# Length of the shared slot schedule and the drain of the last batch in the cross-attention plus mixture-of-experts kernel

A Trainium2 kernel in raw Bass, reviewed for correctness before it was run.

## The reference

~~~python
import numpy as np
import jax
import jax.numpy as jnp
def _softmax(x, axis=-1):
    return jax.nn.softmax(x, axis=axis)
def _gelu(x):
    return jax.nn.gelu(x, approximate=True)
def _silu(x):
    return jax.nn.silu(x)
def _sigmoid(x):
    return jax.nn.sigmoid(x)
def _layernorm(x, axis=-1, eps=1e-05):
    m = jnp.mean(x, axis=axis, keepdims=True)
    v = jnp.var(x, axis=axis, keepdims=True)
    return (x - m) / jnp.sqrt(v + eps)
def _scatter_add(tgt, idx, src, axis=0):
    return tgt.at[idx].add(src)
def _segment_sum(src, seg, n):
    return jax.ops.segment_sum(src, seg, n)
kernel_name = 'mk_xattn_ffn_d1_seqx_r8_a19e84'
def setup_inputs(seed: int=0):
    np.random.seed(seed)
    _w = jnp.asarray
    def _rec_inputs():
        import jax
        import jax.numpy as jnp
        _rk = jax.random.key(seed)
        x = -0.0002928 + 1 * jax.random.normal(jax.random.fold_in(_rk, 1), (4, 512, 128), jnp.float32)
        _lenS = 512 - jax.random.randint(jax.random.fold_in(_rk, 7), (4,), 0, max(1, 512 // 4) + 1, jnp.int32)
        _lenS2 = 32 - jax.random.randint(jax.random.fold_in(_rk, 8), (4,), 0, max(1, 32 // 4) + 1, jnp.int32)
        _ctx_1024P = jax.random.normal(jax.random.fold_in(_rk, 11), (4, 16, 128), jnp.float32)
        _ctx_1024c = jax.random.dirichlet(jax.random.fold_in(_rk, 511), 0.3 * jnp.ones((16,), jnp.float32), (4, 32))
        _ctx_1024t = jnp.einsum('bsk,bkd->bsd', _ctx_1024c, _ctx_1024P)
        _ctx_1024t = _ctx_1024t * jax.lax.rsqrt(jnp.mean(jnp.square(_ctx_1024t)) + 1e-12) * 0.953939
        ctx_1024 = -1.39393e-06 + 0.999914 * (_ctx_1024t + 0.3 * jax.random.normal(jax.random.fold_in(_rk, 611), (4, 32, 128), jnp.float32))
        _validS = jnp.arange(512)[None, :] < _lenS[:, None]
        _validS2 = jnp.arange(32)[None, :] < _lenS2[:, None]
        _causal = jnp.tril(jnp.ones((512, 512), dtype=bool))
        mask_Bx1xSxS2_ff0 = jnp.where(jnp.ones((4, 1, 512, 32), dtype=bool), 0.0, -1000000000.0).astype(jnp.float32)
        return (x, ctx_1024, mask_Bx1xSxS2_ff0)
    x, ctx_1024, mask_Bx1xSxS2_ff0 = _rec_inputs()
    def _L0_xattn_setup():
        import jax, jax.numpy as jnp
        import numpy as np
        B, S, D, H = (2, 256, 128, 16)
        HD = D // H
        def _split_heads(x):
            b, s, _ = x.shape
            return x.reshape(b, s, H, HD).transpose(0, 2, 1, 3)
        key = jax.random.key(seed)
        ks = jax.random.split(key, 12)
        init = lambda k, shape: jax.random.normal(k, shape, dtype=jnp.float32) * (1.0 / np.sqrt(shape[0]))
        return {'q': jax.random.normal(ks[0], (B, S, D), dtype=jnp.float32), 'k': jax.random.normal(ks[1], (B, S, D), dtype=jnp.float32), 'v': jax.random.normal(ks[2], (B, S, D), dtype=jnp.float32), 'mask': jnp.zeros((B, 1, S, S), dtype=jnp.float32), 'Wq': init(ks[3], (D, D)), 'bq': jnp.zeros((D,), jnp.float32), 'Wk': init(ks[4], (D, D)), 'bk': jnp.zeros((D,), jnp.float32), 'Wv': init(ks[5], (D, D)), 'bv': jnp.zeros((D,), jnp.float32), 'Wo': init(ks[6], (D, D)), 'bo': jnp.zeros((D,), jnp.float32)}
    _L0_xattn_all = _L0_xattn_setup()
    _L0_xattn_in = {k: v for k, v in _L0_xattn_all.items() if k in ('Wq', 'bq', 'Wk', 'bk', 'Wv', 'bv', 'Wo', 'bo')}
    del _L0_xattn_all
    def _L0_ffn_setup():
        import jax, jax.numpy as jnp
        import numpy as np
        QMAX = 127.0
        def _quant_dequant(w):
            scale = jnp.max(jnp.abs(w), axis=-1, keepdims=True) / QMAX
            scale = jnp.maximum(scale, 1e-08)
            q = jnp.clip(jnp.round(w / scale), -QMAX, QMAX)
            return q * scale
        key = jax.random.key(seed)
        ks = jax.random.split(key, 7)
        B, S, D, F, E, NS = (2, 256, 128, 256, 8, 1)
        std = 1.0 / np.sqrt(D)
        x = jax.random.normal(ks[0], (B, S, D), dtype=jnp.float32)
        router_w = _quant_dequant(jax.random.normal(ks[1], (E, D), dtype=jnp.float32) * std)
        router_b = jnp.zeros((E,), dtype=jnp.float32)
        w_up = _quant_dequant(jax.random.normal(ks[2], (E, F, D), dtype=jnp.float32) * std)
        w_down = _quant_dequant(jax.random.normal(ks[3], (E, D, F), dtype=jnp.float32) / np.sqrt(F))
        shared_w_up = _quant_dequant(jax.random.normal(ks[4], (NS, F, D), dtype=jnp.float32) * std)
        shared_w_down = _quant_dequant(jax.random.normal(ks[5], (NS, D, F), dtype=jnp.float32) / np.sqrt(F))
        return {'x': x, 'router_w': router_w, 'router_b': router_b, 'w_up': w_up, 'w_down': w_down, 'shared_w_up': shared_w_up, 'shared_w_down': shared_w_down}
    _L0_ffn_all = _L0_ffn_setup()
    _L0_ffn_in = {k: v for k, v in _L0_ffn_all.items() if k in ('router_w', 'router_b', 'w_up', 'w_down', 'shared_w_up', 'shared_w_down')}
    del _L0_ffn_all
    return {'x': x, 'ctx_1024': ctx_1024, 'mask_Bx1xSxS2_ff0': mask_Bx1xSxS2_ff0, 'L0_xattn_Wq': _L0_xattn_in['Wq'], 'L0_xattn_bq': _L0_xattn_in['bq'], 'L0_xattn_Wk': _L0_xattn_in['Wk'], 'L0_xattn_bk': _L0_xattn_in['bk'], 'L0_xattn_Wv': _L0_xattn_in['Wv'], 'L0_xattn_bv': _L0_xattn_in['bv'], 'L0_xattn_Wo': _L0_xattn_in['Wo'], 'L0_xattn_bo': _L0_xattn_in['bo'], 'L0_ffn_router_w': _L0_ffn_in['router_w'], 'L0_ffn_router_b': _L0_ffn_in['router_b'], 'L0_ffn_w_up': _L0_ffn_in['w_up'], 'L0_ffn_w_down': _L0_ffn_in['w_down'], 'L0_ffn_shared_w_up': _L0_ffn_in['shared_w_up'], 'L0_ffn_shared_w_down': _L0_ffn_in['shared_w_down']}
def reference(x, ctx_1024, mask_Bx1xSxS2_ff0, L0_xattn_Wq, L0_xattn_bq, L0_xattn_Wk, L0_xattn_bk, L0_xattn_Wv, L0_xattn_bv, L0_xattn_Wo, L0_xattn_bo, L0_ffn_router_w, L0_ffn_router_b, L0_ffn_w_up, L0_ffn_w_down, L0_ffn_shared_w_up, L0_ffn_shared_w_down):
    import jax
    import jax.numpy as jnp
    def _L0_xattn_ref(q, k, v, mask, Wq, bq, Wk, bk, Wv, bv, Wo, bo):
        import jax, jax.numpy as jnp
        import numpy as np
        B, S, D, H = (2, 256, 128, 16)
        HD = D // H
        def _split_heads(x):
            b, s, _ = x.shape
            return x.reshape(b, s, H, HD).transpose(0, 2, 1, 3)
        qh = _split_heads(q @ Wq + bq)
        kh = _split_heads(k @ Wk + bk)
        vh = _split_heads(v @ Wv + bv)
        scores = jnp.einsum('bhqd,bhkd->bhqk', qh, kh) / jnp.sqrt(jnp.float32(D))
        scores = scores + mask * -1000000000.0
        attn = jax.nn.softmax(scores, axis=-1)
        out = jnp.einsum('bhqk,bhkd->bhqd', attn, vh)
        out = out.transpose(0, 2, 1, 3).reshape(q.shape[0], -1, D)
        return out @ Wo + bo
    def _L0_ffn_ref(x, router_w, router_b, w_up, w_down, shared_w_up, shared_w_down):
        import jax, jax.numpy as jnp
        import numpy as np
        QMAX = 127.0
        def _quant_dequant(w):
            scale = jnp.max(jnp.abs(w), axis=-1, keepdims=True) / QMAX
            scale = jnp.maximum(scale, 1e-08)
            q = jnp.clip(jnp.round(w / scale), -QMAX, QMAX)
            return q * scale
        B, S, D = x.shape
        E = router_w.shape[0]
        TOPK = 2
        xt = x.reshape(-1, D)
        logits = xt @ router_w.T + router_b
        probs = jax.nn.softmax(logits, axis=-1)
        top_vals, top_idx = jax.lax.top_k(probs, TOPK)
        top_vals = top_vals / jnp.sum(top_vals, axis=-1, keepdims=True)
        combine = jnp.sum(jax.nn.one_hot(top_idx, E, dtype=xt.dtype) * top_vals[..., None], axis=1)
        h = jnp.einsum('td,efd->tef', xt, w_up)
        y = jnp.einsum('tef,edf->ted', jax.nn.silu(h), w_down)
        out = jnp.einsum('ted,te->td', y, combine)
        hs = jnp.einsum('td,sfd->tsf', xt, shared_w_up)
        out = out + jnp.einsum('tsf,sdf->td', jax.nn.silu(hs), shared_w_down)
        return out.reshape(B, S, D)
    x = x + _L0_xattn_ref(_layernorm(x, axis=-1), ctx_1024, ctx_1024, mask_Bx1xSxS2_ff0, L0_xattn_Wq, L0_xattn_bq, L0_xattn_Wk, L0_xattn_bk, L0_xattn_Wv, L0_xattn_bv, L0_xattn_Wo, L0_xattn_bo)
    x = x + _L0_ffn_ref(_layernorm(x, axis=-1), L0_ffn_router_w, L0_ffn_router_b, L0_ffn_w_up, L0_ffn_w_down, L0_ffn_shared_w_up, L0_ffn_shared_w_down)
    return x
_drawn_inputs = setup_inputs
def setup_inputs(seed=0):
    import zlib
    import numpy as np
    out = dict(_drawn_inputs(seed))
    spreads = {'L0_xattn_bq': (0.0, 0.405),
     'L0_xattn_bk': (0.0, 0.8),
     'L0_xattn_bv': (0.0, 0.1),
     'L0_xattn_bo': (0.0, 0.1),
     'L0_ffn_router_b': (0.0, 0.1)}
    factors = {}
    for name, (base, spread) in spreads.items():
        noise = np.random.default_rng([zlib.crc32(name.encode()), seed]).standard_normal(out[name].shape)
        drawn = base * np.exp(spread * noise) if base else spread * noise
        out[name] = jnp.asarray(drawn.astype(out[name].dtype))
    for name, factor in factors.items():
        out[name] = (out[name] * factor).astype(out[name].dtype)
    return out
~~~

## The kernel before

This version deadlocked:

~~~text
DeadlockException: Deadlock detected!
simulate(): machine quiescent with 5 timeline(s) still parked — deadlock:
  core 0 I-2602: parked on SemWait { wait: SyncWait { sync_type: semaphore, id: 97, ant_name: Some("barrier_Pool_Activation_PE_DVE_SP_release"), wait_mode: sem_ge_imm, wait_value: Some(1), wait_reg: None }, receive_overhead_ns: 4 }
  core 0 I-2604: parked on SemWait { wait: SyncWait { sync_type: semaphore, id: 97, ant_name: Some("barrier_Pool_Activation_PE_DVE_SP_release"), wait_mode: sem_ge_imm, wait_value: Some(1), wait_reg: None }, receive_overhead_ns: 12 }
  core 0 I-2606: parked on SemWait { wait: SyncWait { sync_type: semaphore, id: 97, ant_name: Some("barrier_Pool_Activation_PE_DVE_SP_release"), wait_mode: sem_ge_imm, wait_value: Some(1), wait_reg: None }, receive_overhead_ns: 11 }
  core 0 I-2610: parked on SemWait { wait: SyncWait { sync_type: semaphore, id: 96, ant_name: Some("barrier_Pool_Activation_PE_DVE_SP_gather"), wait_mode: sem_ge_imm, wait_value: Some(4), wait_reg: None }, receive_overhead_ns: 8 }
  core 0 I-69: parked on SemWait { wait: SyncWait { sync_type: semaphore, id: 167, ant_name: Some("res_ready"), wait_mode: sem_ge_imm, wait_value: Some(4), wait_reg: None }, receive_overhead_ns: 0 }
  Core 0: SP is stuck at I-69 (DMACopy, kernel.py:179): res_ready (Sem167) is 3 and must be >= 4. Everything found on this core that adds to it has run; DVE I-1527 (TensorTensor, kernel.py:455) is the last in program order.
[cut]
~~~

~~~python
from contextlib import ExitStack
import numpy as np
import concourse.bass as bass
from concourse import mybir
F32 = mybir.dt.float32
F32R = mybir.dt.float32r
BF16 = mybir.dt.bfloat16
U32 = mybir.dt.uint32
ALU = mybir.AluOpType
ACT = mybir.ActivationFunctionType
AX_X = mybir.AxisListType.X
P = 128
B, S, D = 4, 512, 128
CTX = 32
H, HD = 16, 8
GH = P // CTX
NG = H // GH
NT = S // P
E, F = 8, 256
NE = E + 1
FC = F // P
NU = NE * FC
TOPK = 2
WCUT = 3
RING, LONG = 4, 6
PARTS = 3
SCALE = 1.0 / float(np.sqrt(np.float32(D)))
MASK_SCALE = -1000000000.0
LN_EPS = 1e-5
C_IDENT = 0
C_HEAD = C_IDENT + P
C_GROUP = C_HEAD + H
C_IOTA = C_GROUP + GH
C_END = C_IOTA + E
UP0 = 12
DOWN_LAG = 5
SLOTS_OF_BATCH = 2 * NE
NK = B * NE
OUT_LAG = 2 * NE + DOWN_LAG - 1
SLOTS = UP0 + SLOTS_OF_BATCH * B + DOWN_LAG
FIRST = dict(stats=0, apply=0, xt=1, xcopy=1, q=2, qhi=2, qlo=2,
             score=[3, 4, 5, 6], evac=[3, 4, 5, 6], shift=[3, 4, 5, 6], exp=[3, 4, 5, 6],
             rowsum=[4, 5, 6, 7], norm=[4, 5, 6, 7], pt=[5, 6, 7, 8],
             pv=9, ot=9, wo=10, x2=10, apply2=10, x2t=11, x2hi=11, x2lo=11,
             logit=12, top=12, tanh=12, weigh=12, turn=13, turned=13)
LATER = dict(stats=0, apply=1, xt=2, xcopy=2, q=3, qhi=3, qlo=4,
             score=[5, 6, 7, 8], evac=[6, 7, 8, 9], shift=[6, 7, 8, 9], exp=[10, 10, 10, 10],
             rowsum=[11, 11, 12, 12], norm=[12, 12, 13, 13], pt=[14, 15, 16, 17],
             pv=18, ot=18, wo=19, x2=20, apply2=21, x2t=22, x2hi=22, x2lo=22,
             logit=23, top=24, tanh=24, weigh=25, turn=26, turned=26)
def begins(b):
    return 0 if b == 0 else UP0 + SLOTS_OF_BATCH * b - 25
def due(b, slot, stage, j=None):
    at = (FIRST if b == 0 else LATER)[stage]
    return slot - begins(b) == (at if j is None else at[j])
def shape_constants():
    c = np.zeros((P, C_END), np.float32)
    p = np.arange(P)
    c[:, C_IDENT:C_HEAD] = np.eye(P, dtype=np.float32)
    c[:, C_HEAD:C_GROUP] = p[:, None] // HD == np.arange(H)[None, :]
    c[:, C_GROUP:C_IOTA] = p[:, None] // CTX == np.arange(GH)[None, :]
    c[:, C_IOTA:C_END] = np.arange(E)[None, :]
    return c
def expert_constants():
    rows = np.arange(PARTS * E)
    pick = rows[:, None] % E == np.arange(E)[None, :]
    return np.repeat(pick, P, axis=1).astype(np.float32)
def xattn_moe(nc: bass.Bass, x, ctx_t, mask, wq, bq, wk, bk, wv, bv, wo, bo,
              router_t, router_b, w_up_t, w_down_t, consts, pick_const, out):
    with ExitStack() as stack:
        def sb(name, shape, dt=F32):
            return stack.enter_context(nc.sbuf_tensor(name, shape, dt))
        def bank(name):
            return stack.enter_context(nc.psum_tensor(name, [P, S], F32))
        def sem(name):
            return stack.enter_context(nc.semaphore(name))
        cst = sb("cst", [P, C_END])
        ident = cst[:, C_IDENT:C_HEAD]
        pick32 = sb("pick32", [PARTS * E, E * P])
        pick = sb("pick", [PARTS * E, E * P], BF16)
        ident16 = sb("ident16", [P, P], BF16)
        xin = sb("xin", [P, B, NT, D])
        msk = sb("msk", [P, B, NT, CTX])
        ctxt = sb("ctxt", [D, B, CTX])
        ctxrep = sb("ctxrep", [D, B, GH, CTX])
        wq_s, wk_s, wv_s, wo_s = sb("wq_s", [D, D]), sb("wk_s", [D, D]), sb("wv_s", [D, D]), sb("wo_s", [D, D])
        bq_s, bk_s = sb("bq_s", [D, 1]), sb("bk_s", [D, 1])
        bv_s, bo_s, rb_s = sb("bv_s", [P, D]), sb("bo_s", [P, D]), sb("rb_s", [P, E])
        rt = sb("rt", [D, E])
        rt_hi, rt_lo = sb("rt_hi", [D, E], F32R), sb("rt_lo", [D, E], F32R)
        wup, wup_hi, wup_lo = (sb(n, [D, WCUT, NU * P // WCUT], t) for n, t in (("wup", F32), ("wup_hi", F32R), ("wup_lo", F32R)))
        wdn, wdn_hi, wdn_lo = (sb(n, [P, WCUT, NU * D // WCUT], t) for n, t in (("wdn", F32), ("wdn_hi", F32R), ("wdn_lo", F32R)))
        kt = sb("kt", [D, B, CTX])
        kblk = sb("kblk", [D, 2, H, CTX])
        kblk_hi, kblk_lo = sb("kblk_hi", [D, B, H * CTX], F32R), sb("kblk_lo", [D, B, H * CTX], F32R)
        vrep = sb("vrep", [P, B, D])
        vblk = sb("vblk", [P, B, D])
        minus_half = sb("minus_half", [P, NT])
        stats = sb("stats", [P, NT, 6])
        mv = sb("mv", [P, 2, NT, 2])
        vareps = sb("vareps", [P, NT])
        rstd = sb("rstd", [P, 2, NT])
        xn = sb("xn", [P, NT, D])
        xnt = sb("xnt", [D, S])
        qt_hi, qt_lo = sb("qt_hi", [D, S], F32R), sb("qt_lo", [D, S], F32R)
        score = sb("score", [P, NT, H, CTX])
        rowmax = sb("rowmax", [P, NT, H])
        prob = sb("prob", [P, NT, H, CTX])
        rowsum, rsum = sb("rowsum", [P, NT, H]), sb("rsum", [P, NT, H])
        probt = sb("probt", [P, NG, S])
        ot = sb("ot", [D, S])
        xb = sb("xb", [P, B, NT, D])
        x2 = sb("x2", [P, B, NT, D])
        xn2 = sb("xn2", [P, NT, D])
        x2t_hi, x2t_lo = sb("x2t_hi", [D, 2, S], F32R), sb("x2t_lo", [D, 2, S], F32R)
        logit = sb("logit", [P, NT, E])
        top = sb("top", [P, NT, 8])
        topi = sb("topi", [P, NT, 8], U32)
        lead = sb("lead", [P, NT])
        tanh = sb("tanh", [P, NT])
        topw = sb("topw", [P, NT, TOPK])
        hot = sb("hot", [P, TOPK, NT, E])
        comb = sb("comb", [P, NT, E])
        rest1, rest2 = sb("rest1", [P, NT, E]), sb("rest2", [P, NT, E])
        parts = sb("parts", [P, NT, PARTS, E], BF16)
        combt = sb("combt", [PARTS * E, S], BF16)
        silu = sb("silu", [P, RING, S])
        hin = sb("hin", [P, RING, S])
        hin_hi, hin_lo = sb("hin_hi", [P, LONG, S], F32R), sb("hin_lo", [P, LONG, S], F32R)
        yt = sb("yt", [D, S])
        hid = [bank("hid0"), bank("hid1")]
        yacc = bank("yacc")
        cbc = bank("cbc")
        turn_a, turn_b = bank("turn_a"), bank("turn_b")
        sc_a, sc_b = bank("sc_a"), bank("sc_b")
        in_x = [sem(f"in_x{b}") for b in range(B)]
        in_ctx, in_cst, in_wq, in_wk, in_wv, in_mask = sem("in_ctx"), sem("in_cst"), sem("in_wq"), sem("in_wk"), sem("in_wv"), sem("in_mask")
        in_bv, in_bo, in_wo, in_router, in_up, in_down = sem("in_bv"), sem("in_bo"), sem("in_wo"), sem("in_router"), sem("in_up"), sem("in_down")
        out_stored = sem("out_stored")
        k_done, v_done = sem("k_done"), sem("v_done")
        xt_done, q_done, s_done, ptr_done, pv_done = sem("xt_done"), sem("q_done"), sem("s_done"), sem("ptr_done"), sem("pv_done")
        wo_done, x2t_done, logit_done, ct_done, cbc_done = sem("wo_done"), sem("x2t_done"), sem("logit_done"), sem("ct_done"), sem("cbc_done")
        up_done, down_done, outt_done = sem("up_done"), sem("down_done"), sem("outt_done")
        ctxrep_ready, upw_hi, downw_hi = sem("ctxrep_ready"), sem("upw_hi"), sem("downw_hi")
        xnt_copied, qhi_ready, prob_ready, pt_copied, ot_ready = sem("xnt_copied"), sem("qhi_ready"), sem("prob_ready"), sem("pt_copied"), sem("ot_ready")
        x2hi_ready, tanh_ready, silu_ready, hi_ready, yt_ready = sem("x2hi_ready"), sem("tanh_ready"), sem("silu_ready"), sem("hi_ready"), sem("yt_ready")
        dve_step = sem("dve_step")
        kt_ready, kblk0_ready, vblk_ready, const_ready, upw_lo = sem("kt_ready"), sem("kblk0_ready"), sem("vblk_ready"), sem("const_ready"), sem("upw_lo")
        stats_ready, xn_ready, qlo_ready, max_ready, rsum_ready = sem("stats_ready"), sem("xn_ready"), sem("qlo_ready"), sem("max_ready"), sem("rsum_ready")
        score_evac = sem("score_evac")
        x2_ready, stats2_ready, xn2_ready, x2lo_ready = sem("x2_ready"), sem("stats2_ready"), sem("xn2_ready"), sem("x2lo_ready")
        logit_ready, lead_ready, parts_ready, combt_ready, scaled_ready = sem("logit_ready"), sem("lead_ready"), sem("parts_ready"), sem("combt_ready"), sem("scaled_ready")
        lo0_ready, res_ready = sem("lo0_ready"), sem("res_ready")
        pool_step = sem("pool_step")
        rstd_ready, rstd2_ready, shifted_ready, normed_ready = sem("rstd_ready"), sem("rstd2_ready"), sem("shifted_ready"), sem("normed_ready")
        xb_ready, kblk_ready, downw_lo, lo1_ready = sem("xb_ready"), sem("kblk_ready"), sem("downw_lo"), sem("lo1_ready")
        def shared(k):
            return k % NE == 0
        def scaled_upto(n):
            return (n // NU) * (NU - FC) + max(0, n % NU - FC + 1)
        def expert_in(slot):
            k = (slot - UP0) // 2
            return k
        block = stack.enter_context(nc.Block())
        @block.sync
        def _(sp):
            sp.dma_start(xin[:, 0], x[0].rearrange("(p j) d -> p j d", j=NT)).then_inc(in_x[0], 16)
            sp.dma_start(cst[:, :], consts).then_inc(in_cst, 16)
            sp.dma_start(wq_s[:, :], wq).then_inc(in_wq, 16)
            sp.dma_start(bq_s[:, :], bq.rearrange("(d a) -> d a", a=1)).then_inc(in_wq, 16)
            sp.dma_start(msk[:, :, :, :], mask.rearrange("b a (p j) k -> p (b a) j k", j=NT)).then_inc(in_mask, 16)
            sp.dma_start(wup[:, :, :], w_up_t).then_inc(in_up, 16)
            sp.dma_start(xin[:, 1], x[1].rearrange("(p j) d -> p j d", j=NT)).then_inc(in_x[1], 16)
            sp.dma_start(wdn[:, :, :], w_down_t).then_inc(in_down, 16)
            for b in range(2, B):
                sp.dma_start(xin[:, b], x[b].rearrange("(p j) d -> p j d", j=NT)).then_inc(in_x[b], 16)
            for b in range(B):
                sp.wait_ge(res_ready, b + 1)
                sp.dma_start(out[b].rearrange("(p j) d -> p j d", j=NT), x2[:, b]).then_inc(out_stored, 16)
            sp.wait_ge(out_stored, 16 * B)
        @block.gpsimd
        def _(pool):
            steps = [0]
            def own(ins):
                steps[0] += 1
                ins.then_inc(pool_step, 1)
                pool.wait_ge(pool_step, steps[0])
            def root(which, done):
                own(nc.gpsimd.tensor_scalar(vareps[:, :], mv[:, which, :, 1], LN_EPS, None, ALU.add))
                nc.gpsimd.tensor_tensor(rstd[:, which, :], vareps[:, :], minus_half[:, :], ALU.pow).then_inc(done, 1)
            def attention(b, slot):
                if due(b, slot, "stats"):
                    pool.wait_ge(stats_ready, b + 1)
                    root(0, rstd_ready)
                    if b:
                        pool.wait_ge(kt_ready, 1)
                        own(nc.gpsimd.tensor_tensor(kblk[:, 1], kt[:, b].unsqueeze(1).broadcast_to([D, H, CTX]),
                                                    cst[:, C_HEAD:C_GROUP].unsqueeze(2).broadcast_to([D, H, CTX]), ALU.mult))
                        flat = kblk[:, 1].rearrange("p h k -> p (h k)")
                        own(nc.gpsimd.tensor_copy(kblk_hi[:, b], flat))
                        nc.gpsimd.tensor_tensor(kblk_lo[:, b], flat, kblk_hi[:, b].bitcast(F32),
                                                ALU.subtract).then_inc(kblk_ready, 1)
                for j in range(NT):
                    if due(b, slot, "shift", j):
                        pool.wait_ge(max_ready, NT * b + j + 1)
                        nc.gpsimd.tensor_tensor(score[:, j], score[:, j], rowmax[:, j].unsqueeze(2).broadcast_to([P, H, CTX]),
                                                ALU.subtract).then_inc(shifted_ready, 1)
                for j in range(NT):
                    if due(b, slot, "norm", j):
                        pool.wait_ge(rsum_ready, NT * b + j + 1)
                        nc.gpsimd.tensor_tensor(prob[:, j], prob[:, j], rsum[:, j].unsqueeze(2).broadcast_to([P, H, CTX]),
                                                ALU.mult).then_inc(normed_ready, 1)
                if due(b, slot, "ot"):
                    if b == 0:
                        pool.wait_ge(in_bo, 16)
                    pool.wait_ge(in_x[b], 16)
                    nc.gpsimd.tensor_tensor(xb[:, b], xin[:, b], bo_s[:, :].unsqueeze(1).broadcast_to([P, NT, D]),
                                            ALU.add).then_inc(xb_ready, 1)
                if due(b, slot, "x2"):
                    pool.wait_ge(stats2_ready, b + 1)
                    root(1, rstd2_ready)
            own(nc.gpsimd.memset(minus_half[:, :], -0.5))
            for slot in range(SLOTS):
                k = expert_in(slot) - 1
                if slot % 2 == 0 and 0 <= k < NK:
                    n = FC * k + 1
                    pool.wait_ge(hi_ready, n + 1)
                    nc.gpsimd.tensor_tensor(hin_lo[:, n % LONG], hin[:, n % RING], hin_hi[:, n % LONG].bitcast(F32),
                                            ALU.subtract).then_inc(lo1_ready, 1)
                for b in range(B):
                    attention(b, slot)
                if 10 <= slot < 10 + WCUT:
                    c = slot - 10
                    pool.wait_ge(downw_hi, c + 1)
                    nc.gpsimd.tensor_tensor(wdn_lo[:, c], wdn[:, c], wdn_hi[:, c].bitcast(F32), ALU.subtract).then_inc(downw_lo, 1)
        @block.scalar
        def _(act):
            act.dma_start(ctxt[:, :, :], ctx_t).then_inc(in_ctx, 16)
            act.dma_start(wk_s[:, :], wk).then_inc(in_wk, 16)
            act.dma_start(bk_s[:, :], bk.rearrange("(d a) -> d a", a=1)).then_inc(in_wk, 16)
            act.dma_start(wv_s[:, :], wv).then_inc(in_wv, 16)
            act.dma_start(bv_s[:, :], bv.partition_broadcast(P)).then_inc(in_bv, 16)
            act.dma_start(wo_s[:, :], wo).then_inc(in_wo, 16)
            act.dma_start(bo_s[:, :], bo.partition_broadcast(P)).then_inc(in_bo, 16)
            act.dma_start(rb_s[:, :], router_b.partition_broadcast(P)).then_inc(in_router, 16)
            act.dma_start(rt[:, :], router_t).then_inc(in_router, 16)
            act.dma_start(pick32[:, :], pick_const).then_inc(in_router, 16)
            def silu_chunk(n):
                act.wait_ge(up_done, n + 1)
                if shared(n // FC):
                    if n >= RING:
                        act.wait_ge((lo0_ready, lo1_ready)[n % FC], (n - RING) // FC + 1)
                    nc.scalar.activation(hin[:, n % RING], hid[n % FC][:, :], ACT.Silu).then_inc(silu_ready, 1)
                else:
                    if n >= RING and scaled_upto(n - RING) > 0:
                        act.wait_ge(scaled_ready, scaled_upto(n - RING))
                    nc.scalar.activation(silu[:, n % RING], hid[n % FC][:, :], ACT.Silu).then_inc(silu_ready, 1)
            def round_chunk(n):
                if shared(n // FC):
                    act.wait_ge(silu_ready, n + 1)
                else:
                    act.wait_ge(scaled_ready, scaled_upto(n))
                if n >= LONG:
                    act.wait_ge(down_done, n - LONG + 1)
                nc.scalar.activation(hin_hi[:, n % LONG], hin[:, n % RING], ACT.Copy).then_inc(hi_ready, 1)
            def attention(b, slot):
                if due(b, slot, "xcopy"):
                    act.wait_ge(xt_done, b + 1)
                    nc.scalar.activation(xnt[:, :], turn_a[:, :], ACT.Copy).then_inc(xnt_copied, 1)
                if due(b, slot, "qhi"):
                    act.wait_ge(q_done, b + 1)
                    nc.scalar.activation(qt_hi[:, :], turn_b[:, :], ACT.Identity, bias=bq_s[:, :]).then_inc(qhi_ready, 1)
                for j in range(NT):
                    if due(b, slot, "exp", j):
                        act.wait_ge(shifted_ready, NT * b + j + 1)
                        nc.scalar.activation(prob[:, j], score[:, j], ACT.Exp).then_inc(prob_ready, 1)
                for j in range(NT):
                    if due(b, slot, "pt", j):
                        act.wait_ge(ptr_done, NT * b + j + 1)
                        nc.scalar.activation(probt[:, :, j * P:(j + 1) * P],
                                             (turn_a, turn_b)[j % 2][:, :].rearrange("p (g t) -> p g t", g=NG),
                                             ACT.Copy).then_inc(pt_copied, 1)
                if due(b, slot, "ot"):
                    act.wait_ge(pv_done, b + 1)
                    nc.scalar.activation(ot[:, :], sc_a[:, :], ACT.Copy).then_inc(ot_ready, 1)
                if due(b, slot, "x2hi"):
                    act.wait_ge(x2t_done, b + 1)
                    nc.scalar.activation(x2t_hi[:, b % 2], turn_a[:, :], ACT.Copy).then_inc(x2hi_ready, 1)
                if due(b, slot, "tanh"):
                    act.wait_ge(lead_ready, b + 1)
                    nc.scalar.activation(tanh[:, :], lead[:, :], ACT.Tanh, scale=0.5).then_inc(tanh_ready, 1)
            act.wait_ge(in_ctx, 16)
            nc.scalar.activation(ctxrep[:, :, :, :], ctxt[:, :, :].unsqueeze(2).broadcast_to([D, B, GH, CTX]),
                                 ACT.Copy).then_inc(ctxrep_ready, 1)
            for slot in range(SLOTS):
                k = expert_in(slot)
                if 0 <= k < NK:
                    for c in range(FC):
                        (silu_chunk, round_chunk)[slot % 2](FC * k + c)
                f, s = divmod(slot - UP0 - OUT_LAG, SLOTS_OF_BATCH)
                if f >= 0 and s == 0 and f < B:
                    act.wait_ge(down_done, NU * (f + 1))
                    nc.scalar.activation(yt[:, :], yacc[:, :], ACT.Copy).then_inc(yt_ready, 1)
                for b in range(B):
                    attention(b, slot)
                if 3 <= slot < 3 + WCUT:
                    if slot == 3:
                        act.wait_ge(in_up, 16)
                    nc.scalar.activation(wup_hi[:, slot - 3], wup[:, slot - 3], ACT.Copy).then_inc(upw_hi, 1)
                if 7 <= slot < 7 + WCUT:
                    if slot == 7:
                        act.wait_ge(in_down, 16)
                    nc.scalar.activation(wdn_hi[:, slot - 7], wdn[:, slot - 7], ACT.Copy).then_inc(downw_hi, 1)
        @block.vector
        def _(dve):
            steps = [0]
            def own(ins):
                steps[0] += 1
                ins.then_inc(dve_step, 1)
                dve.wait_ge(dve_step, steps[0])
            def layernorm_stats(src, which, done):
                for j in range(NT):
                    last = nc.vector.bn_stats(stats[:, j, :], src[:, j, :])
                own(last)
                for j in range(NT):
                    last = nc.vector.bn_aggr(mv[:, which, j, :], stats[:, j, :])
                last.then_inc(done, 1)
            def layernorm_apply(dst, src, which, done):
                for j in range(NT):
                    last = nc.vector.tensor_scalar(dst[:, j, :], src[:, j, :], mv[:, which, j, 0:1], rstd[:, which, j:j + 1],
                                                   ALU.subtract, ALU.mult)
                last.then_inc(done, 1)
            def setup_keys():
                dve.wait_ge(in_cst, 16)
                dve.wait_ge(k_done, 1)
                nc.vector.tensor_scalar(kt[:, :, :].rearrange("p b k -> p (b k)"), hid[0][:, 0:B * CTX], bk_s[:, :], SCALE,
                                        ALU.add, ALU.mult).then_inc(kt_ready, 1)
                dve.wait_ge(kt_ready, 1)
                own(nc.vector.tensor_tensor(kblk[:, 0], kt[:, 0].unsqueeze(1).broadcast_to([D, H, CTX]),
                                            cst[:, C_HEAD:C_GROUP].unsqueeze(2).broadcast_to([D, H, CTX]), ALU.mult))
                flat = kblk[:, 0].rearrange("p h k -> p (h k)")
                own(nc.vector.tensor_copy(kblk_hi[:, 0], flat))
                nc.vector.tensor_tensor(kblk_lo[:, 0], flat, kblk_hi[:, 0].bitcast(F32), ALU.subtract).then_inc(kblk0_ready, 1)
            def setup_values():
                dve.wait_ge(v_done, 1)
                dve.wait_ge(in_bv, 16)
                own(nc.vector.tensor_tensor(vrep[:, :, :], yacc[:, :].rearrange("p (b d) -> p b d", b=B),
                                            bv_s[:, :].unsqueeze(1).broadcast_to([P, B, D]), ALU.add))
                groups = cst[:, C_GROUP:C_IOTA].unsqueeze(1).unsqueeze(3).broadcast_to([P, B * NG, GH, HD])
                nc.vector.tensor_tensor(vblk[:, :, :].rearrange("p b (g j d) -> p (b g) j d", g=NG, j=GH),
                                        vrep[:, :, :].rearrange("p b (g j d) -> p (b g) j d", g=NG, j=GH),
                                        groups, ALU.mult).then_inc(vblk_ready, 1)
            def setup_router():
                dve.wait_ge(in_router, 48)
                nc.vector.tensor_copy(pick[:, :], pick32[:, :])
                nc.vector.tensor_copy(ident16[:, :], ident)
                own(nc.vector.tensor_copy(rt_hi[:, :], rt[:, :]))
                nc.vector.tensor_tensor(rt_lo[:, :], rt[:, :], rt_hi[:, :].bitcast(F32), ALU.subtract).then_inc(const_ready, 1)
            def attention(b, slot):
                if due(b, slot, "stats"):
                    dve.wait_ge(in_x[b], 16)
                    layernorm_stats(xin[:, b], 0, stats_ready)
                    if b == 0:
                        setup_keys()
                if due(b, slot, "apply"):
                    dve.wait_ge(rstd_ready, b + 1)
                    layernorm_apply(xn, xin[:, b], 0, xn_ready)
                    if b == 0:
                        setup_values()
                if due(b, slot, "qlo"):
                    dve.wait_ge(qhi_ready, b + 1)
                    nc.vector.scalar_tensor_tensor(qt_lo[:, :], turn_b[:, :], bq_s[:, :], qt_hi[:, :].bitcast(F32),
                                                   ALU.add, ALU.subtract).then_inc(qlo_ready, 1)
                for j in range(NT):
                    if due(b, slot, "evac", j):
                        if j == 0 and b == 0:
                            dve.wait_ge(in_mask, 16)
                        dve.wait_ge(s_done, NT * b + j + 1)
                        nc.vector.scalar_tensor_tensor(score[:, j], msk[:, b, j].unsqueeze(1).broadcast_to([P, H, CTX]), MASK_SCALE,
                                                       (sc_a, sc_b)[j % 2][:, :].rearrange("p (h k) -> p h k", h=H),
                                                       ALU.mult, ALU.add).then_inc(score_evac, 1)
                        dve.wait_ge(score_evac, NT * b + j + 1)
                        nc.vector.tensor_reduce(rowmax[:, j], score[:, j], AX_X, ALU.max).then_inc(max_ready, 1)
                for j in range(NT):
                    if due(b, slot, "rowsum", j):
                        dve.wait_ge(prob_ready, NT * b + j + 1)
                        own(nc.vector.tensor_reduce(rowsum[:, j], prob[:, j], AX_X, ALU.add))
                        nc.vector.reciprocal(rsum[:, j], rowsum[:, j]).then_inc(rsum_ready, 1)
                if due(b, slot, "x2"):
                    dve.wait_ge(wo_done, b + 1)
                    dve.wait_ge(xb_ready, b + 1)
                    nc.vector.tensor_tensor(x2[:, b], sc_b[:, :].rearrange("p (j d) -> p j d", j=NT), xb[:, b],
                                            ALU.add).then_inc(x2_ready, 1)
                    dve.wait_ge(x2_ready, b + 1)
                    layernorm_stats(x2[:, b], 1, stats2_ready)
                if due(b, slot, "apply2"):
                    dve.wait_ge(rstd2_ready, b + 1)
                    layernorm_apply(xn2, x2[:, b], 1, xn2_ready)
                if due(b, slot, "x2lo"):
                    dve.wait_ge(x2hi_ready, b + 1)
                    nc.vector.tensor_tensor(x2t_lo[:, b % 2], turn_a[:, :], x2t_hi[:, b % 2].bitcast(F32),
                                            ALU.subtract).then_inc(x2lo_ready, 1)
                if due(b, slot, "top"):
                    dve.wait_ge(logit_done, b + 1)
                    nc.vector.tensor_tensor(logit[:, :, :], turn_b[:, 0:NT * E].rearrange("p (j e) -> p j e", j=NT),
                                            rb_s[:, :].unsqueeze(1).broadcast_to([P, NT, E]), ALU.add).then_inc(logit_ready, 1)
                    dve.wait_ge(logit_ready, b + 1)
                    for j in range(NT):
                        last = nc.vector.max(top[:, j, :], logit[:, j, :])
                    own(last)
                    nc.vector.tensor_tensor(lead[:, :], top[:, :, 0], top[:, :, 1], ALU.subtract).then_inc(lead_ready, 1)
                    for j in range(NT):
                        last = nc.vector.max_index(topi[:, j, :], top[:, j, :], logit[:, j, :])
                    own(last)
                    for c in range(TOPK):
                        last = nc.vector.tensor_tensor(hot[:, c], cst[:, C_IOTA:C_END].unsqueeze(1).broadcast_to([P, NT, E]),
                                                       topi[:, :, c:c + 1].broadcast_to([P, NT, E]), ALU.is_equal)
                    own(last)
                if due(b, slot, "weigh"):
                    dve.wait_ge(tanh_ready, b + 1)
                    nc.vector.tensor_scalar(topw[:, :, 0], tanh[:, :], 0.5, 0.5, ALU.mult, ALU.add)
                    own(nc.vector.tensor_scalar(topw[:, :, 1], tanh[:, :], -0.5, 0.5, ALU.mult, ALU.add))
                    for c in range(TOPK):
                        last = nc.vector.tensor_tensor(hot[:, c], hot[:, c], topw[:, :, c:c + 1].broadcast_to([P, NT, E]), ALU.mult)
                    own(last)
                    own(nc.vector.tensor_tensor(comb[:, :, :], hot[:, 0], hot[:, 1], ALU.add))
                    own(nc.vector.tensor_copy(parts[:, :, 0, :], comb[:, :, :]))
                    own(nc.vector.tensor_tensor(rest1[:, :, :], comb[:, :, :], parts[:, :, 0, :], ALU.subtract))
                    own(nc.vector.tensor_copy(parts[:, :, 1, :], rest1[:, :, :]))
                    own(nc.vector.tensor_tensor(rest2[:, :, :], rest1[:, :, :], parts[:, :, 1, :], ALU.subtract))
                    nc.vector.tensor_copy(parts[:, :, 2, :], rest2[:, :, :]).then_inc(parts_ready, 1)
                if due(b, slot, "turned"):
                    dve.wait_ge(ct_done, b + 1)
                    nc.vector.tensor_copy(combt[:, :], turn_a[0:PARTS * E, 0:S // 2].bitcast(BF16)).then_inc(combt_ready, 1)
            def scale_chunk(n):
                k = n // FC
                dve.wait_ge(silu_ready, n + 1)
                dve.wait_ge(cbc_done, (k // NE) * E + k % NE)
                if n >= RING and n % FC == 1:
                    dve.wait_ge(lo1_ready, (n - RING) // FC + 1)
                nc.vector.tensor_tensor(hin[:, n % RING], silu[:, n % RING], cbc[:, :], ALU.mult).then_inc(scaled_ready, 1)
            for slot in range(SLOTS):
                k = expert_in(slot)
                if slot % 2 == 0 and 0 <= k - 1 < NK:
                    n = FC * (k - 1)
                    dve.wait_ge(hi_ready, n + 1)
                    nc.vector.tensor_tensor(hin_lo[:, n % LONG], hin[:, n % RING], hin_hi[:, n % LONG].bitcast(F32),
                                            ALU.subtract).then_inc(lo0_ready, 1)
                if slot % 2 == 1 and 0 <= k < NK and not shared(k):
                    for c in range(FC):
                        scale_chunk(FC * k + c)
                f, s = divmod(slot - UP0 - OUT_LAG - 1, SLOTS_OF_BATCH)
                if f >= 0 and s == 0 and f < B:
                    dve.wait_ge(outt_done, f + 1)
                    nc.vector.tensor_tensor(x2[:, f], sc_b[:, :].rearrange("p (j d) -> p j d", j=NT), x2[:, f],
                                            ALU.add).then_inc(res_ready, 1)
                for b in range(B):
                    attention(b, slot)
                if 6 <= slot < 6 + WCUT:
                    c = slot - 6
                    dve.wait_ge(upw_hi, c + 1)
                    nc.vector.tensor_tensor(wup_lo[:, c], wup[:, c], wup_hi[:, c].bitcast(F32), ALU.subtract).then_inc(upw_lo, 1)
                if slot == 9:
                    setup_router()
        @block.tensor
        def _(pe):
            def split_product(dst, stationary, moving, start=True, stop=True):
                (s_hi, s_lo), (m_hi, m_lo) = stationary, moving
                nc.tensor.matmul(dst, s_hi, m_hi, start=start, stop=False)
                nc.tensor.matmul(dst, s_lo, m_hi, start=False, stop=False)
                return nc.tensor.matmul(dst, s_hi, m_lo, start=False, stop=stop)
            def weight(w, n):
                c = n % NU
                per = NU // WCUT
                return w[:, c // per, (c % per) * P:(c % per + 1) * P]
            def up(n):
                b = n // NU
                if n == 0:
                    pe.wait_ge(upw_lo, WCUT)
                if n % NU == 0:
                    pe.wait_ge(x2lo_ready, b + 1)
                if n >= FC:
                    pe.wait_ge(silu_ready, n - FC + 1)
                split_product(hid[n % FC][:, :], (weight(wup_hi, n), weight(wup_lo, n)),
                              (x2t_hi[:, b % 2], x2t_lo[:, b % 2])).then_inc(up_done, 1)
            def broadcast_weights(k):
                if k % NE == 1:
                    pe.wait_ge(combt_ready, k // NE + 1)
                before = scaled_upto(FC * k - 1)
                if before:
                    pe.wait_ge(scaled_ready, before)
                e = k % NE - 1
                nc.tensor.matmul(cbc[:, :], pick[:, e * P:(e + 1) * P], combt[:, :], start=True, stop=True).then_inc(cbc_done, 1)
            def down(n):
                c = n % NU
                if n == 0:
                    pe.wait_ge(downw_lo, WCUT)
                if c == 0 and n:
                    pe.wait_ge(yt_ready, n // NU)
                pe.wait_ge((lo0_ready, lo1_ready)[n % FC], n // FC + 1)
                split_product(yacc[:, :], (weight(wdn_hi, n), weight(wdn_lo, n)), (hin_hi[:, n % LONG], hin_lo[:, n % LONG]),
                              start=(c == 0), stop=(c == NU - 1)).then_inc(down_done, 1)
            def turn_output(f):
                pe.wait_ge(yt_ready, f + 1)
                if f + 2 < B:
                    pe.wait_ge(score_evac, NT * (f + 3))
                for j in range(NT):
                    last = nc.tensor.transpose(sc_b[:, j * P:(j + 1) * P], yt[:, j * P:(j + 1) * P], ident)
                last.then_inc(outt_done, 1)
            def attention(b, slot):
                if due(b, slot, "xt"):
                    pe.wait_ge(xn_ready, b + 1)
                    if b:
                        pe.wait_ge(pt_copied, NT * b - 1)
                    for j in range(NT):
                        last = nc.tensor.transpose(turn_a[:, j * P:(j + 1) * P], xn[:, j, :], ident)
                    last.then_inc(xt_done, 1)
                if due(b, slot, "q"):
                    if b == 0:
                        pe.wait_ge(in_wq, 32)
                    else:
                        pe.wait_ge(pt_copied, NT * b)
                    pe.wait_ge(xnt_copied, b + 1)
                    nc.tensor.matmul(turn_b[:, :], wq_s[:, :], xnt[:, :], start=True, stop=True).then_inc(q_done, 1)
                for j in range(NT):
                    if due(b, slot, "score", j):
                        if j == 0:
                            pe.wait_ge(qlo_ready, b + 1)
                            if b == 0:
                                pe.wait_ge(kblk0_ready, 1)
                            else:
                                pe.wait_ge(kblk_ready, b)
                                pe.wait_ge(ot_ready, b)
                        if j == 1 and b:
                            pe.wait_ge(x2_ready, b)
                        if j >= 2:
                            pe.wait_ge(score_evac, NT * b + j - 1)
                        t = slice(j * P, (j + 1) * P)
                        split_product((sc_a, sc_b)[j % 2][:, :], (qt_hi[:, t], qt_lo[:, t]),
                                      (kblk_hi[:, b], kblk_lo[:, b])).then_inc(s_done, 1)
                for j in range(NT):
                    if due(b, slot, "pt", j):
                        pe.wait_ge(normed_ready, NT * b + j + 1)
                        if j >= 2:
                            pe.wait_ge(pt_copied, NT * b + j - 1)
                        for g in range(NG):
                            last = nc.tensor.transpose((turn_a, turn_b)[j % 2][:, g * P:(g + 1) * P],
                                                       prob[:, j, g * GH:(g + 1) * GH].rearrange("p h k -> p (h k)"), ident)
                        last.then_inc(ptr_done, 1)
                if due(b, slot, "pv"):
                    pe.wait_ge(pt_copied, NT * (b + 1))
                    if b == 0:
                        pe.wait_ge(vblk_ready, 1)
                    for g in range(NG):
                        rows = slice(g * CTX, (g + 1) * CTX)
                        last = nc.tensor.matmul(sc_a[rows, :], vblk[:, b, rows], probt[:, g, :], start=True, stop=True)
                    last.then_inc(pv_done, 1)
                if due(b, slot, "wo"):
                    pe.wait_ge(ot_ready, b + 1)
                    if b == 0:
                        pe.wait_ge(in_wo, 16)
                    if b >= 2:
                        pe.wait_ge(res_ready, b - 1)
                    for j in range(NT):
                        last = nc.tensor.matmul(sc_b[:, j * D:(j + 1) * D], ot[:, j * P:(j + 1) * P], wo_s[:, :], start=True, stop=True)
                    last.then_inc(wo_done, 1)
                if due(b, slot, "x2t"):
                    pe.wait_ge(xn2_ready, b + 1)
                    for j in range(NT):
                        last = nc.tensor.transpose(turn_a[:, j * P:(j + 1) * P], xn2[:, j, :], ident)
                    last.then_inc(x2t_done, 1)
                if due(b, slot, "logit"):
                    pe.wait_ge(x2lo_ready, b + 1)
                    if b == 0:
                        pe.wait_ge(const_ready, 1)
                    if b + 1 < B:
                        pe.wait_ge(qlo_ready, b + 2)
                    for j in range(NT):
                        t = slice(j * P, (j + 1) * P)
                        last = split_product(turn_b[:, j * E:(j + 1) * E], (x2t_hi[:, b % 2, t], x2t_lo[:, b % 2, t]),
                                             (rt_hi[:, :], rt_lo[:, :]))
                    last.then_inc(logit_done, 1)
                if due(b, slot, "turn"):
                    pe.wait_ge(parts_ready, b + 1)
                    for j in range(NT):
                        last = nc.tensor.transpose(turn_a[0:PARTS * E, j * P // 2:(j + 1) * P // 2].bitcast(BF16),
                                                   parts[:, j].rearrange("p a e -> p (a e)"), ident16[:, :])
                    last.then_inc(ct_done, 1)
            pe.wait_ge(in_ctx, 16)
            pe.wait_ge(in_wk, 32)
            nc.tensor.matmul(hid[0][:, 0:B * CTX], wk_s[:, :], ctxt[:, :, :].rearrange("d b k -> d (b k)"),
                             start=True, stop=True).then_inc(k_done, 1)
            pe.wait_ge(in_wv, 16)
            pe.wait_ge(ctxrep_ready, 1)
            for b in range(B):
                last = nc.tensor.matmul(yacc[:, b * D:(b + 1) * D], ctxrep[:, b].rearrange("d j k -> d (j k)"), wv_s[:, :],
                                        start=True, stop=True)
            last.then_inc(v_done, 1)
            pe.wait_ge(in_cst, 16)
            for slot in range(SLOTS):
                k = expert_in(slot)
                if slot % 2 == 0 and 0 <= k < NK:
                    for c in range(FC):
                        up(FC * k + c)
                    if not shared(k):
                        broadcast_weights(k)
                k = (slot - UP0 - DOWN_LAG) // 2
                if slot % 2 == 1 and 0 <= k < NK:
                    for c in range(FC):
                        down(FC * k + c)
                f, s = divmod(slot - UP0 - OUT_LAG - 1, SLOTS_OF_BATCH)
                if f >= 0 and s == 0 and f < B:
                    turn_output(f)
                for b in range(B):
                    attention(b, slot)
def kernel(**inputs):
    import numpy as _np
    import concourse.bacc as _bacc
    from concourse import mybir as _mybir
    from concourse.bass_utils import run_bass_kernel_spmd as _run
    a = {k: _np.asarray(v) for k, v in inputs.items()}
    w_up = _np.concatenate([a["L0_ffn_shared_w_up"], a["L0_ffn_w_up"]])
    w_down = _np.concatenate([a["L0_ffn_shared_w_down"], a["L0_ffn_w_down"]])
    laid_out = {
        "x": a["x"],
        "ctx_t": a["ctx_1024"].transpose(2, 0, 1),
        "mask": a["mask_Bx1xSxS2_ff0"],
        "wq": a["L0_xattn_Wq"], "bq": a["L0_xattn_bq"],
        "wk": a["L0_xattn_Wk"], "bk": a["L0_xattn_bk"],
        "wv": a["L0_xattn_Wv"], "bv": a["L0_xattn_bv"],
        "wo": a["L0_xattn_Wo"], "bo": a["L0_xattn_bo"],
        "router_t": a["L0_ffn_router_w"].T, "router_b": a["L0_ffn_router_b"],
        "w_up_t": w_up.reshape(NE * F, D).T.reshape(D, WCUT, NU * P // WCUT),
        "w_down_t": w_down.reshape(NE, D, FC, P).transpose(3, 0, 2, 1).reshape(P, WCUT, NU * D // WCUT),
        "consts": shape_constants(),
        "pick_const": expert_constants(),
    }
    nc = _bacc.Bacc("TRN2", target_bir_lowering=False, num_devices=1)
    arrays, args = {}, []
    for name, value in laid_out.items():
        value = _np.ascontiguousarray(value)
        arrays[f"in_{name}"] = value
        args.append(nc.dram_tensor(f"in_{name}", value.shape, _mybir.dt.from_np(value.dtype), kind="ExternalInput").ap())
    args.append(nc.dram_tensor("out_0", (B, S, D), _mybir.dt.float32, kind="ExternalOutput").ap())
    xattn_moe(nc, *args)
    r = _run(nc, [arrays], core_ids=[0])
    return r.results[0]["out_0"]
~~~

## The change

The kernel runs four batches of cross-attention and a top-2 expert FFN as one software pipeline. Every compute engine walks the same list of slots and does whatever falls due in each one. The change derives the number of slots from the last batch's output stage (`OUT_LAG` plus the two slots that copy, turn and add the result) instead of from the last down projection. The fourth batch's turn and residual add then fall inside the schedule, and all four stores can be issued.

~~~diff
--- before.py
+++ after.py
@@ -36,9 +36,9 @@
 DOWN_LAG = 5
 SLOTS_OF_BATCH = 2 * NE
 NK = B * NE
 OUT_LAG = 2 * NE + DOWN_LAG - 1
-SLOTS = UP0 + SLOTS_OF_BATCH * B + DOWN_LAG
+SLOTS = UP0 + SLOTS_OF_BATCH * (B - 1) + OUT_LAG + 2
 FIRST = dict(stats=0, apply=0, xt=1, xcopy=1, q=2, qhi=2, qlo=2,
              score=[3, 4, 5, 6], evac=[3, 4, 5, 6], shift=[3, 4, 5, 6], exp=[3, 4, 5, 6],
              rowsum=[4, 5, 6, 7], norm=[4, 5, 6, 7], pt=[5, 6, 7, 8],
              pv=9, ot=9, wo=10, x2=10, apply2=10, x2t=11, x2hi=11, x2lo=11,
~~~

## The check

The check is the build for the chip, then a run in the instruction-level simulator with its race detector on. The run must end, and the outputs must be finite and agree with the reference within bounds. The ways it can end:

A. it passes
B. a data race: two accesses to the same memory (SBUF, PSUM or DRAM) that nothing orders, a PSUM bank conflict among them
C. a semaphore race: a wait that different increments can meet, or an increment or clear that is not ordered with a wait and can change what the wait sees
D. deadlock or hang: instructions wait on each other for ever, whether the build finds the cycle, the simulator stops, or the run times out
E. NaN or inf turns up in an output or on the way
F. wrong values: finite, but they differ from the reference by more than the check allows
G. a read of memory that was never written or still holds another tile's data, or an access out of bounds
H. the build refuses the kernel: no space, an operand or instruction that the hardware rules do not allow, or a check of the builder such as low-precision accumulation
I. the chip stops the program with an error

## The review, before the run

**Slot count.** `UP0`=12, `SLOTS_OF_BATCH`=18, `DOWN_LAG`=5, `OUT_LAG`=22.
- The old `SLOTS` was 12+72+5=89, so slots ran 0..88. The new value is 12+54+22+2=90, so slots run 0..89.
- The yacc copy of batch f is due at slot 34+18f, which is 88 for f=3.
- `turn_output(f)` and the residual add are due at 35+18f, which is 89 for f=3. The old loop never reached that slot, so `res_ready` stopped at 3. The new loop reaches it.

**What slot 89 adds.**
- `expert_in(89)`=38, above `NK`=36, so no up, silu, scale or round work appears.
- The down index is (89-17)//2=36, also out of range.
- `begins(3)`=41, and 89-41=48 matches no stage.
- Pool's low part runs only on even slots.
- Only `turn_output(3)` and one DVE add are new. Both are instructions already built for f=0..2.

**Waits at the tail.**
- The last down runs at slot 87, and `down_done` reaches 72.
- ACT waits for `NU * 4`=72 and raises `yt_ready` to 4. PE waits for 4 and raises `outt_done` to 4.
- DVE waits for 4 and raises `res_ready` to 4. SP issues the fourth store, and `out_stored` reaches 64.
- The earlier report shows only SP short of an increment and the other engines at the closing barrier, so no other cycle is visible.

**sc_b, the least trusted place.** `turn_output(3)` skips the `score_evac` wait and has no `res_ready` wait, yet it overwrites what DVE read in residual add 2 (slot 71).
- The order is transitive. The last `down` pair waits for `lo0_ready` 36, which DVE raises at slot 84, after that read in its in-order stream.
- `turn_output(2)` at 71 follows x2(3) at 61, because `up(54)` waited for `x2lo_ready` 4.
- Batches 0 and 1 wait for `score_evac` 12 and 16. `wo` of batches 2 and 3 waits for `res_ready` 1 and 2.
- Score j=1 waits for `x2_ready`.

**Other banks.**
- sc_a: score j=0 waits for `ot_ready`. pv follows all evacuations through `pt_copied`.
- turn_a: xt waits for `pt_copied` 4b-1. x2t(b) follows q(b+1), which waited for `xnt_copied`; x2t(3), which has no q(4) before it, follows pv's wait for `pt_copied` 16. The next pt follows `combt_ready`, awaited in `broadcast_weights`.
- turn_b: q waits for `pt_copied` 4b. `logit` waits for `qlo_ready` b+2.
- hid waits for `silu_ready` n-1. cbc waits for `scaled_upto`. yacc waits for `yt_ready` before each new start.

**SBUF rings.**
- `hin`: a shared write waits for lo0/lo1 of n-4. The DVE write waits for lo1, or comes after its own lo0 by a wait in between: `hi_ready`, which ACT raises after a later `scaled_ready`, or `cbc_done` behind `combt_ready`.
- `silu` waits for `scaled_upto(n-4)`, which also covers the shared chunks that skip it.
- `hin_hi` waits for `down_done` n-5. The low halves inherit that through `hi_ready`.
- `x2t_hi`/`x2t_lo` alternate by `b % 2`. Slot 45 rewrites half 0 after its last up at 28.
- `yt`: the copy at 88 waits for downs that follow the turn at 71.
- `x2[:, 3]`: its store waits for `res_ready` 4, and nothing writes it later.

**Semaphores.** Each compute semaphore has one incrementing engine. Semaphores shared by several DMAs are awaited only at their full sum (32, 48, 64).

**Values.**
- Tokens are p*4+j on load and on store, and columns are j*128+p throughout.
- Head and group masks agree with the pt and pv layouts. Weight chunk order agrees with `weight(w, n)`.
- `0.5 ± 0.5*tanh(lead/2)` equals the renormalised top-2 softmax.
- Three bf16 parts rebuild the combine weight. The split f32r products keep the router close to fp32.
- `mask * -1e9` and `SCALE` are applied as in the reference.
- The yacc group is started at c=0 and holds no second open group. No tile is read before it is written.

**Remaining doubt.** The earlier run stopped before its outputs were compared, so the numbers rest on reading alone. A detector that reports only at the end could also still speak.

A 0.88, B 0.03, C 0.01, D 0.02, E 0.01, F 0.03, G 0.01, H 0.005, I 0.005.

Forecast: A.

## The result

The version passed the check.

## Why

The earlier stop and the changed line fit together.

**Where the earlier version stopped.** SP's stream ends with four stores, each behind `sp.wait_ge(res_ready, b + 1)`. The only line that raises `res_ready` is DVE's residual add in the slot loop. It runs when `slot - UP0 - OUT_LAG - 1` is 18f, which is slots 35, 53, 71 and 89.

The old `SLOTS` was 12+72+5=89, so the last trip was slot 88. Three increments were emitted and the fourth store needed four. The report says so: "res_ready (Sem167) is 3 and must be >= 4". The other four engines were parked at the closing barrier. This was not a cycle: nothing held the fourth increment, because no instruction existed to make it.

**What the new count adds.** 12+54+22+2=90, so slot 89 exists.
- Expert work is out of range there: 38 against `NK`=36 for up, and 36 for down.
- Batch 3 is 48 slots past its start, and no stage is due there.
- That leaves `turn_output(3)` on PE and one add on DVE.

A bound one lower, `OUT_LAG + 1`, gives 89 again: the stop shown above. A larger bound would add empty trips (not run).

**The chain at the end.** PE's last `down` is at slot 87 and brings `down_done` to 72. ACT waits for `NU * (f + 1)`=72 at slot 88. PE waits for `yt_ready` 4, DVE for `outt_done` 4, and SP for `res_ready` 4. No step in this chain waits on a later one.

**`sc_b`, used again by the new turn.** `turn_output(3)` has no wait naming DVE's read at slot 71. PE's last `down` pair needs `lo0_ready` 36, which DVE raises at slot 84, after that read. `down(70)` precedes the turn in PE's stream. For f=2 the order is also indirect: `up(54)` at slot 66 waits for `x2lo_ready` 4, raised by DVE after it read `sc_b` for x2(3). For f=0 and f=1 the explicit waits on `score_evac` 12 and 16 and on `res_ready` 1 and 2 name the order. The last pair is also implied: `wo` follows PE's waits on `normed_ready` 12 and 16, which rest on row sums that DVE takes at slots 35 and 53, after the residual adds of those slots.

**`yt`.** ACT rewrites it at slot 88 after `down_done` 72. The last of those downs follow the turn at slot 71 in PE's stream, so the previous contents have been read.

**Other reused buffers.** Most are covered by a wait that the rewriting engine has already passed.
- `score` and `rowmax`: DVE waited for `prob_ready`, which follows Pool's shift and ACT's exp.
- `prob`: ACT waited for `ptr_done`. `probt`: ACT waited for `pv_done`.
- `xn`: DVE waited for `qhi_ready`, which follows `q_done` and so PE's transposes.
- `rsum`: DVE waited for `wo_done`, which lies behind `normed_ready`.
- `parts`: DVE waited for the previous batch's `ct_done`. `combt`: DVE waits for `ct_done`. PE raises it after the previous batch's last `broadcast_weights`.

**Not settled.** The pass gives no error margins. It does not separate the parts of the precision scheme (f32r halves, three bf16 parts of `comb`), because no run leaves one out. Nor does it show how many of the indirect orderings could lose a wait before the check failed.

## On a chip

By the Trainium skill's page "ScalarE: Activation LUTs", the chip evaluates functions from tables with an error budget per function, so Exp, Silu and Tanh need not be exact there. How the chip rounds on the writes to `F32R` tiles, and so how close the router stays to fp32 when two logits nearly tie, rests on nothing shown.

## The review in hindsight

The forecast was right. The deciding step was to compute both slot counts and the due slots of the last batch's output stages. The old last slot was 88, the residual add of batch 3 falls at 89, and the new loop reaches it. The review then checked the expert, down and attention work that could fall due in slot 89 and found it out of range, so the change added only two pieces of work.

It also closed the likeliest new hazard, the turn over `sc_b` with no explicit wait on the previous residual add. It followed `lo0_ready` 36 back to DVE's slot 84 instead of trusting program distance.

There is a real gap. Its buffer list covers the expert rings, `x2t_hi`, `yt` and `x2`, but has no line for, among others, `score`, `rowmax`, `prob`, `probt`, `xn`, `rsum`, `parts` or `combt`, all rewritten every batch and read by another engine. They are ordered, as the section above shows, but the review did not show it.

## What to carry to other kernels

When several engines walk one shared list of slots, take the trip count from the latest due slot of any stage, plus one, and check it against the last batch on every engine. Count increments against the consumer's highest wait: here one missing trip left the semaphore one short, and the run stopped at the final store while the other engines waited at the closing barrier. When a longer loop lets a stage run once more, list what that trip newly executes and find what orders its buffers, since the guards of earlier trips may be switched off at the end.
